# A change to a kernel

A Trainium2 kernel in raw Bass. Each change is traced through the code before it is run; then its result is given, and at the end why.

## The inputs

From the reference program:

~~~python
kernel_name = 'mk_gnn_preln_d4_gnn_r8_c3aec7'
~~~

The reference program's inputs, by name, type and shape:

~~~text
x: float32 [1250, 512]
src: int32 [20000]
dst: int32 [20000]
edge_type_2: int32 [20000]
node_vec1: float32 [1250, 1]
L0_gnn_f_w1: float32 [64, 16]
L0_gnn_f_b1: float32 [16]
L0_gnn_f_w2: float32 [16, 16]
L0_gnn_f_b2: float32 [16]
L0_gnn_s1_w: float32 [4, 16, 512]
L0_gnn_s1_b: float32 [4, 512]
L0_gnn_b1_w: float32 [4, 16, 512]
L0_gnn_b1_b: float32 [4, 512]
L0_gnn_wq: float32 [4, 512, 512]
L0_gnn_bq: float32 [4, 512]
L0_gnn_wk: float32 [4, 512, 512]
L0_gnn_bk: float32 [4, 512]
L0_gnn_wv: float32 [4, 512, 512]
L0_gnn_bv: float32 [4, 512]
L0_gnn_wo: float32 [4, 512, 512]
L0_gnn_bo: float32 [4, 512]
L0_gnn_s2_w: float32 [4, 16, 512]
L0_gnn_s2_b: float32 [4, 512]
L0_gnn_b2_w: float32 [4, 16, 512]
L0_gnn_b2_b: float32 [4, 512]
L0_gnn_m_w1: float32 [4, 512, 512]
L0_gnn_m_b1: float32 [4, 512]
L0_gnn_m_w2: float32 [4, 512, 512]
L0_gnn_m_b2: float32 [4, 512]
L1_gnn_wc: float32 [512, 512]
L1_gnn_wn: float32 [512, 512]
L1_gnn_bias: float32 [512]
L2_gnn_basis1: float32 [30, 512, 512]
L2_gnn_att1: float32 [2, 30]
L2_gnn_gate_w1: float32 [2, 512, 1]
L2_gnn_root1: float32 [512, 512]
L2_gnn_bias1: float32 [512]
L2_gnn_basis2: float32 [30, 512, 512]
L2_gnn_att2: float32 [2, 30]
L2_gnn_gate_w2: float32 [2, 512, 1]
L2_gnn_root2: float32 [512, 512]
L2_gnn_bias2: float32 [512]
L3_gnn_label: int32 [1]
L3_gnn_W1_l: float32 [512, 512]
L3_gnn_W1_r: float32 [512, 512]
L3_gnn_b1: float32 [512]
L3_gnn_W2_l: float32 [512, 512]
L3_gnn_W2_r: float32 [512, 512]
L3_gnn_b2: float32 [512]
~~~

## The kernel

This version passes the check below. Parts that the changes do not touch are left out, as marked.

~~~python
from contextlib import ExitStack
import numpy as np
import concourse.bass as bass
from concourse import mybir
F32, F32R, F16, BF16 = mybir.dt.float32, mybir.dt.float32r, mybir.dt.float16, mybir.dt.bfloat16
I32 = mybir.dt.int32
ALU, ACT, AX = mybir.AluOpType, mybir.ActivationFunctionType, mybir.AxisListType
N, D, E = 1250, 512, 20000
P = 125
T = N // P
KD = D // 128
HEADS, BLOCKS, BASES = 4, 4, 30
DH = D // HEADS
COND, FREQS = 16, 32
# ... lines 15 to 27 left out
BIG = 1.0e30
# ... lines 29 to 36 left out
        self.slot, self.full, self.reuse, self.emptied = slot, full, reuse, emptied
# ... lines 38 to 45 left out
def plan_block(w):
# ... lines 47 to 69 left out
    g["down"] = [w.take() for _ in range(T)]
# ... lines 71 to 81 left out
def plan_post():
    w, g = PostWalk(), {}
    def tiles(*names):
        for name in names:
            g[name] = [w.take() for _ in range(T)]
    def woven(*names):
        for name in names:
            g[name] = []
        for _ in range(T):
            for name in names:
                g[name].append(w.take())
    tiles("beta1")
    woven("mean1", "self1")
    tiles(("msg", 0, 0), ("agg", 0, 0), ("msg", 0, 1), ("agg", 0, 1))
    tiles(("msg", 1, 0), ("agg", 1, 0), ("msg", 1, 1), ("agg", 1, 1))
    tiles(("sage", 0))
    woven(("mean3", 0), ("self3", 0))
    tiles(("sage", 1))
    woven(("mean3", 1), ("self3", 1))
# ... lines 101 to 106 stand in the diff
def plan_scores():
    out, last = [], [None, None]
    def add(kind, h, j):
        s = Score(len(out), kind, h, j, last[len(out) % 2])
        last[s.slot] = s
        out.append(s)
# ... lines 113 to 123 left out
def build(nc, a, out):
    stack = ExitStack()
    with stack:
# ... lines 127 to 131 left out
        mixed_d = nc.dram_tensor("mixed_d", (2, D, D), F32, kind="Internal").ap()
        gate_rows_d = nc.dram_tensor("gate_rows_d", (2, 2, D), F32, kind="Internal").ap()
        ct2_d = nc.dram_tensor("ct2_d", (N, N), F16, kind="Internal").ap()
        crow_d = nc.dram_tensor("crow_d", (N, N), F16, kind="Internal").ap()
        x = sb("x", [P, T, D], F32)
        yT = sb("yT", [128, KD, N], F32)
        big = sb("big", [128, T * D], F32)
        vrow = big[0:P, :].rearrange("p (t d) -> p t d", d=D)
        hidT = big[:, 0:KD * N].rearrange("p (k n) -> p k n", n=N)
        w = [sb(f"w{s}", [128, KD, D], F32) for s in range(3)]
        ident = sb("ident", [128, 128], F32)
        brow = sb("brow", [P, 3, D], F32)
# ... lines 144 to 155 left out
        gate = sb("gate", [P, T, 2], F32)
        ps = stack.enter_context(nc.psum_tensor("ps", [128, 8 * 512], F32))
# ... lines 158 to 239 left out
        ct, typed1, mneg = per_node_rows(F16, 0), per_node_rows(F16, 1), per_node_rows(BF16, 1)
# ... lines 241 to 332 left out
        py = so("py", [P, 2, D], F32)
        pieces = so("pieces", [P, 2, T, D], F32R)
        counts_r = so("counts_r", [P, 2, T, P], F32R)
        ct2 = so("ct2", [P, T, N], F16)
        agg_all = so("agg", [128, T * D], F32)
        agg = agg_all[0:P, :].rearrange("p (t d) -> p t d", d=D)
# ... lines 339 to 341 left out
        mixed = [[big[:, r * KD * D:(r + 1) * KD * D].rearrange("p (k n) -> p k n", n=D) for r in range(2)],
                 [w[0], w[1]]]
        gate_row = [big[0:P, 2 * KD * D:2 * KD * D + 2 * D].rearrange("p (r d) -> p r d", d=D), brow[:, 0:2, :]]
        post_in = sem("post_in")
        pw_in = sem("pw_in")
        ct2_in = sem("ct2_in")
        post_full = sem("post_full")
# ... lines 349 to 353 left out
        mixed_out = sem("mixed_out")
        mixed_in = sem("mixed_in")
        wx_in = sem("wx_in")
        root_in = sem("root_in")
        gate_rows_out = sem("gate_rows_out")
        gate_rows_in = [sem(f"gate_rows_in{b}") for b in range(2)]
# ... lines 360 to 363 left out
        ctr_in = sem("ctr_in")
        ct0_ready = sem("ct0_ready")
# ... lines 366 to 368 left out
        row_ready = sem("row_ready")
        first_piece = sem("first_piece")
        pieces_ready = sem("pieces_ready")
        counts_ready = sem("counts_ready")
        rows3_in = sem("rows3_in")
# ... lines 374 to 376 left out
        mixed_ready = sem("mixed_ready")
        agg_ready = sem("agg_ready")
        pbias_done = sem("pbias_done")
# ... lines 380 to 382 left out
        def _(sp):
# ... lines 384 to 386 left out
            sp.dma_start(att_w[:].rearrange("p r b -> p (r b)"), a["att"][0:2 * BASES].partition_broadcast(128)).then_inc(att_in, 16)
# ... lines 388 to 391 left out
            for layer in range(2):
                for r in range(2):
                    sp.dma_start(gate_rows_d[layer, r, :].rearrange("(k p) -> k p", p=128),
                                 a["gate_w"].rearrange("p (a k r) -> a r k p", a=2, r=2)[layer, r, :, :],
                                 allow_slow_non_contiguous=True).then_inc(gate_rows_out, 16)
            sp.wait_ge(payload_ready, 1)
            sp.dma_start(noise, a["node_vec1"].partition_broadcast(2 * FREQS)).then_inc(phase_ready, 16)
# ... lines 399 to 402 left out
            def load_block(i):
                sp.dma_start(brow[:], a["brow"][i].partition_broadcast(P)).then_inc(blkc_in, 16)
# ... lines 405 to 415 left out
            for i in range(BLOCKS):
# ... lines 417 to 419 left out
                sp.wait_ge(lin_full, g["v"][-1].full)
                load(0, "wo", i)
                sp.wait_ge(lin_full, g["proj"][HEADS - 1][-1].full)
# ... lines 423 to 431 left out
                if i == BLOCKS - 1:
# ... lines 433 to 437 left out
                sp.wait_ge(lin_full, g["out"][HEADS - 1][-1].full)
                if i + 1 < BLOCKS:
# ... lines 440 to 442 left out
                if i + 1 < BLOCKS:
                    basis_chunks(4, EARLY)
                    sp.wait_ge(lin_full, g["up"][-1].full)
                    load(1, "wq", i + 1)
                    sp.wait_ge(lin_full, g["down"][0].full)
                    sp.wait_ge(xbias_done, 2 * i + 2)
                    load_block(i + 1)
                    basis_chunks(EARLY, BASES)
                    sp.wait_ge(lin_full, g["down"][-1].full)
                    load(2, "wk", i + 1)
                else:
                    sp.wait_ge(cw_ready, 2 * BLOCKS + 1)
                    sp.wait_ge(turned_ready, 2 * BLOCKS * T)
                    for j, name in ((0, "wv"), (1, "wq")):
                        sp.dma_start(wx[j], a[name][BLOCKS].rearrange("(k p) n -> p k n", p=128)).then_inc(wx_in, 16)
                    basis_chunks(4, EARLY)
                    sp.wait_ge(xbias_done, 2 * BLOCKS + 1)
                    sp.dma_start(brow[:], a["post_rows"][0:3, :].partition_broadcast(P)).then_inc(post_in, 16)
                    basis_chunks(EARLY, BASES)
                sp.wait_ge(lite_mixed, i + 1)
# ... lines 463 to 481 stand in the diff
            for t in range(T):
                sp.wait_ge(tile_ready, t + 1)
                sp.dma_start(out[t * P:(t + 1) * P, :], x[:, t, :]).then_inc(out_done, 16)
            sp.wait_ge(out_done, 16 * T)
        @block.gpsimd
        def _(pool):
# ... lines 488 to 503 left out
            for half in range(2):
                rows = slice(half * FREQS, (half + 1) * FREQS)
                nc.gpsimd.drain()
                nc.gpsimd.iota(freq[rows, :], pattern=[[0, 1]], base=1, channel_multiplier=1,
                               allow_small_or_imprecise_dtypes=True)
                nc.gpsimd.memset(quarter[rows, :], 0.25 * half)
# ... lines 510 to 551 left out
            for i in range(BLOCKS):
                for half in range(2):
# ... lines 554 to 559 left out
                    nc.gpsimd.tensor_tensor(x[:], x[:], brow[:, 1 + half:2 + half, :].to_broadcast([P, T, D]),
                                            ALU.add).then_inc(xbias_done, 1)
                    if i == BLOCKS - 1 and half:
                        pool.wait_ge(skip_in, 32)
                        pool.wait_ge(xbias_done, 2 * BLOCKS)
# ... lines 565 to 570 left out
                    for h in range(HEADS):
                        for j in range(2 * T):
# ... lines 573 to 578 left out
                                pool.wait_ge(sums_read, at(i, HEADS, h))
                            if j % T == 0:
                                nc.gpsimd.tensor_tensor(pacc[:, c0:c0 + nn], prob[:, n % 3, p0:p0 + nn],
                                                        zcol[0:P, :].to_broadcast([P, nn]), ALU.add).then_inc(psum_done, 1)
                            else:
                                pool.wait_ge(psum_done, at(i, EXPS, n))
# ... lines 585 to 594 stand in the diff
            def matrix(name):
                return a[name].rearrange("(k p) n -> p k n", p=128)
            def count_rows(d):
                return d.rearrange("(t p) n -> p t n", p=P)
# ... lines 599 to 614 stand in the diff
            late_load(w[0][:], matrix("W1_l"), g["msg", 1, 0][-1], pw_in)
            late_load(ct, count_rows(crow_d), g["agg", 1, 0][-1], ctr_in)
# ... lines 617 to 624 stand in the diff
            V = nc.vector
            def statistics(count):
                V.drain()
                for t in range(T):
                    V.bn_stats(stats[:, t % 2, :], x[:, t, :])
                    V.drain()
# ... lines 631 to 648 left out
            V.tensor_tensor(oh, bsum[:].unsqueeze(1).to_broadcast([P, BUCKETS, EC]),
                            bucket_iota[:].unsqueeze(2).to_broadcast([P, BUCKETS, EC]), ALU.is_equal)
            V.drain()
            V.tensor_tensor_scan(incl.rearrange("p b c -> p (b c)"), oh.rearrange("p b c -> p (b c)"),
                                 zero[0:P, :].to_broadcast([P, BUCKETS * EC]), 0.0, ALU.add, ALU.add)
# ... lines 654 to 661 left out
            dve.wait_ge(lin_full, jt.full)
# ... lines 663 to 740 left out
            def cond_low(n):
                (c0, nn), job = COLS[n], cj[n]
                dve.wait_ge(cond_hi, n + 1)
                V.scalar_tensor_tensor(out=condS[64:128, c0:c0 + nn],
                                       in0=ps[64:128, 3072 + 512 * job.slot:3072 + 512 * job.slot + nn],
                                       scalar=fb2[64:128, :], in1=condS[64:128, c0:c0 + nn].bitcast(F32),
                                       op0=ALU.add, op1=ALU.subtract).then_inc(lin_empty[job.slot], 1)
# ... lines 748 to 773 left out
            def add_counts(t):
                if t == 0:
                    dve.wait_ge(bucket_placed, GROUPS)
                V.tensor_tensor(ct[:, t, :], ct[:, t, :], typed1[:, t, :], ALU.add).then_inc(ct_ready, 1)
# ... lines 778 to 813 left out
            for i in range(BLOCKS):
                g = plan_block(walk)
                def low_parts(h, part=None, beside=None):
                    for n in PARTS[part]:
# ... lines 818 to 822 left out
                        V.scalar_tensor_tensor(out=qk_lo[:, h % 2, which, c0:c0 + nn], in0=lin_ps(job, 128, nn),
                                               scalar=bcol[:, which, h:h + 1],
                                               in1=qk_hi[:, h % 2, which, c0:c0 + nn].bitcast(F32),
                                               op0=ALU.add, op1=ALU.subtract).then_inc(lin_empty[job.slot], 1)
                def masked_max(h, j):
# ... lines 828 to 830 left out
                    V.tensor_tensor_reduce(out=score_ps(s.slot), in0=score_ps(s.slot), in1=in_quarters(mneg[:, t, c0:c0 + HALF]),
                                           scale=1.0, scalar=-BIG, op0=ALU.add, op1=ALU.max,
# ... lines 833 to 844 left out
                for t, job in enumerate(g["v"]):
                    if i == 0:
                        mask_row(t)
                    dve.wait_ge(lin_full, job.full)
                    V.tensor_tensor(vrow[:, t, :], lin_ps(job, P, D), brow[:, 0, :], ALU.add).then_inc(lin_empty[job.slot], 1)
# ... lines 850 to 854 left out
                if i:
                    dve.wait_ge(mixed_out, 16 * i)
# ... lines 857 to 864 left out
                def add_out(h, t):
                    job = g["out"][h][t]
                    dve.wait_ge(lin_full, job.full)
                    V.scalar_tensor_tensor(out=x[:, t, :], in0=lin_ps(job, P, D), scalar=rden[:, t:t + 1],
                                           in1=x[:, t, :], op0=ALU.mult, op1=ALU.add).then_inc(lin_empty[job.slot], 1)
                for h in range(HEADS):
                    if h == 1:
                        dve.wait_ge(xbias_done, at(i, 2, 1))
                    for j in range(2 * T):
# ... lines 874 to 878 left out
                        V.scalar_tensor_tensor(out=prob[:, n % 3, 0:nn], in0=prob[:, n % 3, 0:nn], scalar=BIG,
                                               in1=ct[:, t, c0:c0 + nn], op0=ALU.min, op1=ALU.mult).then_inc(prob_ready, 1)
# ... lines 881 to 888 left out
                    dve.wait_ge(lin_full, job.full)
# ... lines 890 to 895 left out
                def mix_lite(b0, b1):
                    for b in range(b0, b1):
                        u = i * BASES + b
                        dve.wait_ge(lite_in[u % 4], 16 * (u // 4 + 1))
                        for r in range(2):
                            scale = att_w[:, r, b:b + 1]
                            if b == 0:
                                V.tensor_scalar(lite_acc[:, r, :], lite_ring[:, u % 4, :], scale, None, ALU.mult)
                            else:
                                V.scalar_tensor_tensor(out=lite_acc[:, r, :], in0=lite_ring[:, u % 4, :], scalar=scale,
                                                       in1=lite_acc[:, r, :], op0=ALU.mult, op1=ALU.add)
                        V.drain().then_inc(lite_used, 1)
                    if b1 == BASES:
# ... lines 909 to 913 left out
                dve.wait_ge(xbias_done, 2 * i + 2 if i + 1 < BLOCKS else 2 * BLOCKS + 1)
                def add_down(t):
                    job = g["down"][t]
                    dve.wait_ge(lin_full, job.full)
                    V.tensor_tensor(x[:, t, :], x[:, t, :], lin_ps(job, P, D), ALU.add).then_inc(lin_empty[job.slot], 1)
                def mix_at(t):
                    late = BASES - EARLY
                    mix_lite(EARLY + late * t // T, EARLY + late * (t + 1) // T)
                if i + 1 < BLOCKS:
# ... lines 923 to 928 left out
                        tile_shift(POST_NORM[NORM1], t)
                    V.drain().then_inc(blk_done, 1)
            g = plan_post()
            units = [0]
            def mix(n):
# ... lines 934 to 944 stand in the diff
                            V.tensor_scalar(acc, ring[u % 3][:], scale, None, ALU.mult)
                        else:
# ... lines 947 to 956 stand in the diff
                    if scale is None:
                        V.tensor_tensor(pieces[:, 1, t, :], post_ps(job, P, D), pieces[:, 0, t, :].bitcast(F32),
                                        ALU.subtract).then_inc(post_empty[job.slot], 1)
                    else:
                        V.scalar_tensor_tensor(out=pieces[:, 1, t, :], in0=post_ps(job, P, D), scalar=scale(t),
# ... lines 962 to 967 stand in the diff
                if scale is None:
                    return V.tensor_tensor(rows[:, t, :], rows[:, t, :], post_ps(job, P, D), ALU.add)
                return V.scalar_tensor_tensor(out=rows[:, t, :], in0=post_ps(job, P, D), scalar=scale, in1=rows[:, t, :],
                                              op0=ALU.mult, op1=ALU.add)
            def gate_logits(layer, t):
                dve.wait_ge(row_ready, T * (NORM2, TURN2)[layer] + t + 1)
                if t == 0:
                    dve.wait_ge(gate_rows_in[layer], 16)
                for r in range(2):
                    V.tensor_tensor_reduce(out=ps[0:P, 0:D], in0=py[:, t % 2, :], in1=gate_row[layer][:, r, :],
                                           scale=1.0, scalar=0.0, op0=ALU.mult, op1=ALU.add,
                                           accum_out=gate[:, t, r:r + 1])
                    last = V.drain()
                last.then_inc(gate_read, 1)
            def gates(layer):
                dve.wait_ge(gate_exp, layer + 1)
                V.tensor_scalar(gate[:], gate[:], 1.0, None, ALU.add)
# ... lines 985 to 992 stand in the diff
                V.drain()
                job = g["self1"][t]
                add_to(x, t, job).then_inc(post_empty[job.slot], 1)
                tile_statistics(t)
                mix(1)
                tile_shift(POST_NORM[NORM2], t)
                if t:
                    gate_logits(0, t - 1)
# ... lines 1001 to 1032 stand in the diff
                V.scalar_tensor_tensor(out=agg[:, t, :], in0=post_ps(job, P, D), scalar=per_in[:, t:t + 1],
                                       in1=brow[:, 0, :], op0=ALU.mult, op1=ALU.add).then_inc(post_empty[job.slot], 1)
                V.drain()
                job = g["self3", 0][t]
# ... lines 1037 to 1043 stand in the diff
                V.drain()
                job = g["self3", 1][t]
                add_to(x, t, job).then_inc(post_empty[job.slot], 1)
                V.drain().then_inc(tile_ready, 1)
        @block.scalar
        def _(act):
            A = nc.scalar
            walk = Walk()
            walk.take(), walk.take()
            hj = [walk.take() for _ in range(3)]
            cj = [walk.take() for _ in range(3)]
            act.wait_ge(consts_set, 1)
            A.activation(typed[:].bitcast(F32), zcol[0:P, :].to_broadcast([P, PLACE]), ACT.Copy).then_inc(places_zeroed, 1)
            for g in range(GROUPS):
# ... lines 1058 to 1061 left out
                if g + 1 < GROUPS:
                    A.activation(carry[:, (g + 1) % 2, :], ident16[:], ACT.Copy, scale=same[0:P, g:g + 1]).then_inc(carry_ready, 1)
                if g == PREP[0]:
                    act.wait_ge(norm_ready, 1)
                    for t in range(T):
                        A.activation(x[:, t, :], x[:, t, :], ACT.Relu, bias=nmr[:, t:t + 1], scale=rstd[:, t:t + 1]).then_inc(x0_ready, 1)
                    act.wait_ge(emb_ready, 1)
                    A.activation(emb, turns, ACT.Sin, scale=6.2831850)
                    A.drain().then_inc(emb_ready, 1)
                if g == PREP[1]:
                    for (c0, nn), job in zip(COLS, hj):
                        act.wait_ge(lin_full, job.full)
                        A.activation(z[:, c0:c0 + nn], lin_ps(job, COND, nn), ACT.Identity, bias=fb1[:]).then_inc(lin_empty[job.slot], 1)
                    A.drain()
                    A.activation(zexp, z, ACT.Exp, scale=-1.0).then_inc(zexp_ready, 1)
                if g in COND_AT:
                    (c0, nn), job = COLS[COND_AT.index(g)], cj[COND_AT.index(g)]
                    act.wait_ge(lin_full, job.full)
                    A.activation(condS[:, c0:c0 + nn], lin_ps(job, 128, nn), ACT.Identity, bias=fb2[:]).then_inc(cond_hi, 1)
            def copy_turned(s):
# ... lines 1082 to 1086 left out
                for t0, nt in ((0, 8), (8, T - 8)):
                    last = A.activation(turned_counts(s)[:, t0 * P:(t0 + nt) * P].rearrange("p (t n) -> p t n", n=P),
                                        src_ps[:, t0 * 128:t0 * 128 + nt * (P + 1)].rearrange("p (t n) -> p t n", n=P + 1)[:, :, 0:P],
                                        ACT.Copy, accum_out=edges_out[:, s, t0 // 8:t0 // 8 + 1])
                last.then_inc(crow_copied, 1)
            def norm(k):
                for t in range(T + 1):
                    if t < T:
# ... lines 1095 to 1097 left out
                        A.activation(xn[:, t % 2, :], x[:, t, :], ACT.Identity, bias=nmr[:, t:t + 1],
                                     scale=rstd[:, t:t + 1]).then_inc(xn_ready, 1)
# ... lines 1100 to 1103 left out
            for i in range(BLOCKS):
                g = plan_block(walk)
                act.wait_ge(blkc_in, at(i, 32, 32))
                def high_parts(h, part=None):
                    for n in PARTS[part]:
                        job = g["proj"][h][n]
                        which, (c0, nn) = n // 3, COLS[n % 3]
                        act.wait_ge(lin_full, job.full)
                        A.activation(qk_hi[:, h % 2, which, c0:c0 + nn], lin_ps(job, 128, nn), ACT.Identity,
                                     bias=bcol[:, which, h:h + 1]).then_inc(hi_ready, 1)
                def max_row(h):
                    for n, job in enumerate(g["mrow"][h]):
                        t0, t1 = 4 * n, min(4 * n + 4, T)
                        act.wait_ge(lin_full, job.full)
# ... lines 1118 to 1120 left out
                def copy_o(h, half):
# ... lines 1122 to 1124 left out
                    if h and half == 0:
                        act.wait_ge(lin_full, g["out"][h - 1][-1].full)
# ... lines 1127 to 1146 left out
                for h in range(HEADS):
                    for j in range(2 * T):
# ... lines 1149 to 1153 left out
                        A.activation(in_quarters(prob[:, n % 3, :]), score_ps(s.slot), ACT.Exp, scale=DH ** -0.5).then_inc(exp_done, 1)
# ... lines 1155 to 1167 left out
                for n, job in enumerate(g["up"]):
                    k, (c0, nn) = n % KD, COLS[n // KD]
                    act.wait_ge(lin_full, job.full)
                    A.activation(hidT[:, k, c0:c0 + nn], lin_ps(job, 128, nn), ACT.Relu,
                                 bias=bcol[:, 2, k:k + 1]).then_inc(lin_empty[job.slot], 1)
                if i + 1 < BLOCKS:
                    norm(2 * i + 2)
            g = plan_post()
            def row(stream, t, src_, func, ready, first):
# ... lines 1177 to 1182 left out
                if stream in POST_NORM:
                    A.activation(py[:, t % 2, :], src_[:, t, :], func, bias=nmr[:, t:t + 1],
                                 scale=rstd[:, t:t + 1]).then_inc(row_ready, 1)
                else:
                    A.activation(py[:, t % 2, :], src_[:, t, :], func).then_inc(row_ready, 1)
            def copy_row(stream, t, to):
                act.wait_ge(rows_turned, T * stream + t + 1)
                A.activation(to[:, :, t * P:(t + 1) * P], turn_ps(t)[:, :, 0:P], ACT.Copy).then_inc(rows_copied, 1)
            converted = []
            def convert_counts(counts, gathers, t):
                n = len(converted)
                if n >= 2:
                    act.wait_ge(post_full, converted[n - 2].full)
                A.activation(counts_r[:, n % 2, :, :], counts[:, :, t * P:(t + 1) * P], ACT.Copy).then_inc(counts_ready, 1)
                converted.append(gathers[t])
            def high_parts_and_counts(jobs, counts, gathers, scale=None, rows=None):
                for t in range(2):
                    convert_counts(counts, gathers, t)
                for t, job in enumerate(jobs):
                    act.wait_ge(post_full, job.full)
                    A.activation(pieces[:, 0, t, :], post_ps(job, P, D), ACT.Copy,
                                 scale=1.0 if scale is None else scale(t)).then_inc(first_piece, 1)
                for t in range(T):
                    if t + 2 < T:
                        convert_counts(counts, gathers, t + 2)
                    if rows is not None:
                        stream, src_, func, ready, first, to = rows
                        row(stream, t, src_, func, ready, first)
                        if t:
                            copy_row(stream, t - 1, to)
                if rows is not None:
                    copy_row(stream, T - 1, to)
            def gate_power(layer):
                act.wait_ge(gate_read, T * (layer + 1))
                A.activation(gate[:].rearrange("p t r -> p (t r)"), gate[:].rearrange("p t r -> p (t r)"), ACT.Exp, scale=-1.0)
                A.drain().then_inc(gate_exp, 1)
                act.wait_ge(gate_ready, layer + 1)
            def normed(stream):
                return tile_norm, T * POST_NORM[stream]
            for t in range(T):
                row(NORM1, t, x, ACT.Relu, *normed(NORM1))
                if t:
                    copy_row(NORM1, t - 1, yT)
            copy_row(NORM1, T - 1, yT)
            act.wait_ge(lite_used, BASES * BLOCKS)
            high_parts_and_counts(g["beta1"], ct, g["mean1"], rows=(NORM2, x, ACT.Relu, *normed(NORM2), yT))
            gate_power(0)
            act.wait_ge(ct0_ready, 1)
            high_parts_and_counts(g["msg", 0, 0], ct, g["agg", 0, 0], lambda t: gate[:, t, 0:1])
            high_parts_and_counts(g["msg", 0, 1], ct2, g["agg", 0, 1], lambda t: gate[:, t, 1:2],
                                  rows=(TURN2, agg, ACT.Relu, agg_ready, 0, hidT))
            gate_power(1)
            high_parts_and_counts(g["msg", 1, 0], ct, g["agg", 1, 0], lambda t: gate[:, t, 0:1])
            high_parts_and_counts(g["msg", 1, 1], ct2, g["agg", 1, 1], lambda t: gate[:, t, 1:2],
                                  rows=(NORM3, x, ACT.Relu, *normed(NORM3), yT))
            act.wait_ge(ctr_in, 16)
            high_parts_and_counts(g["sage", 0], ct, g["mean3", 0], rows=(TURN3, agg, ACT.Tanh, agg_ready, T, hidT))
            high_parts_and_counts(g["sage", 1], ct, g["mean3", 1])
        @block.tensor
        def _(pe):
            mm = nc.tensor.matmul
            walk = Walk()
            def reuse(job):
                if job.reuse is not None:
                    pe.wait_ge(lin_empty[job.slot], job.reuse)
# ... lines 1248 to 1252 left out
            hj = [walk.take() for _ in range(3)]
            cj = [walk.take() for _ in range(3)]
# ... lines 1255 to 1259 left out
            for g in range(GROUPS):
                if g >= 2:
                    pe.wait_ge(run_ready, g - 1)
                for j in range(STEPS):
                    n = g * STEPS + j
                    pe.wait_ge(onehot_ready, n + 1)
                    for c0, nn in WIDE:
                        last = mm(ps[0:P, (g % 2) * 1536 + c0:(g % 2) * 1536 + c0 + nn], onehot_dst[:, g % 2, j, :],
                                  onehot_src[:, n % 4, c0:c0 + nn], start=(j == 0), stop=(g == 0 and j == STEPS - 1))
                    last.then_inc(onehot_used, 1)
                if g:
                    pe.wait_ge(carry_ready, g)
                    pe.wait_ge(run_ready, g)
                    for c0, nn in WIDE:
                        last = mm(ps[0:P, (g % 2) * 1536 + c0:(g % 2) * 1536 + c0 + nn], carry[:, g % 2, :],
                                  run[:, (g - 1) % RUNS, c0:c0 + nn], start=False, stop=True)
                    last.then_inc(group_full, 1)
# ... lines 1277 to 1288 left out
            def turn_counts(s):
# ... lines 1290 to 1292 left out
                for t in range(T):
# ... lines 1294 to 1296 left out
                    last = nc.tensor.transpose(dst_ps[:, c0:c0 + P], ct[:, t, s * P:(s + 1) * P], ident16[:])
                last.then_inc(crow_ps_full, 1)
            def row_product(job, lhs, t, weight):
                reuse(job)
                for k in range(KD):
                    last = mm(lin_ps(job, P, D), lhs[:, k, t * P:(t + 1) * P], weight[:, k, :],
                              start=(k == 0), stop=(k == KD - 1))
                last.then_inc(lin_full, 1)
            def col_product(job, lhs, chunk, weight, m):
                c0, nn = COLS[chunk]
                reuse(job)
                for k in range(KD):
                    last = mm(lin_ps(job, 128, nn), weight[:, k, m * 128:(m + 1) * 128], lhs[:, k, c0:c0 + nn],
                              start=(k == 0), stop=(k == KD - 1))
                last.then_inc(lin_full, 1)
# ... lines 1312 to 1314 left out
            def norm_turn(k, t):
# ... lines 1316 to 1319 left out
                for c in range(KD):
# ... lines 1321 to 1323 left out
                    last = mm(o[:, 0:P], y[:, t % 2, c * 128:(c + 1) * 128], ident[0:P, 0:P], start=False, stop=True)
                last.then_inc(turn_full, 1)
# ... lines 1326 to 1348 left out
            def turn(stream, t):
                n = T * stream + t
                pe.wait_ge(row_ready, n + 1)
                if n >= 2:
                    pe.wait_ge(rows_copied, n - 1)
                for k in range(KD):
                    last = nc.tensor.transpose(turn_ps(t)[:, k, 0:P], py[:, t % 2, k * 128:(k + 1) * 128], ident[0:P, 0:P])
                last.then_inc(rows_turned, 1)
            blocks = [plan_block(walk) for _ in range(BLOCKS)]
            norm_tiles(0, lambda t: None, first_products(0, blocks[0]))
            for i in range(BLOCKS):
# ... lines 1360 to 1375 left out
                def max_scores(h, j):
# ... lines 1377 to 1379 left out
                    for b in range(2):
                        c0 = HALVES[j % 2] + b * QUARTER
                        last = mm(score_ps(s.slot)[:, b, :], qk_hi[:, h % 2, 0, t * P:(t + 1) * P],
                                  qk_hi[:, h % 2, 1, c0:c0 + QUARTER], start=True, stop=True)
                    last.then_inc(score_full, 1)
                def exp_scores(h, j):
# ... lines 1386 to 1388 left out
                    rows = slice(t * P, (t + 1) * P)
                    hi, lo = qk_hi[:, h % 2, :, :], qk_lo[:, h % 2, :, :]
                    for b in range(2):
# ... lines 1392 to 1397 left out
                        last = mm(o, ones_r[:, 0:P], mrow[:, cols], start=False, stop=True)
                    last.then_inc(score_full, 1)
                def weighted_values(h, j):
# ... lines 1401 to 1404 left out
                    for b in range(2):
                        last = mm(o_halves[:, b, :], vrow[:, t, h * DH:(h + 1) * DH],
                                  prob[:, n % 3, b * QUARTER:(b + 1) * QUARTER],
                                  start=(t == 0), stop=(t == T - 1))
                    last.then_inc(pv_done, 1)
                def max_row(h):
                    pe.wait_ge(neg_max_ready, at(i, HEADS, h + 1))
                    for n, job in enumerate(g["mrow"][h]):
                        reuse(job)
                        tiles = range(4 * n, min(4 * n + 4, T))
                        for t in tiles:
                            last = mm(lin_ps(job, 1, P + 1, (t - 4 * n) * (P + 1)), nmx[:, t:t + 1], ident_r[:],
                                      start=True, stop=True)
                        last.then_inc(lin_full, 1)
# ... lines 1419 to 1443 left out
                for h in range(HEADS):
# ... lines 1445 to 1469 left out
                    for t in range(T):
                        last = mm(lin_ps(job, P, 1, t), pacc[:, t * P:(t + 1) * P], ones_f[0:P, 0:1], start=True, stop=True)
                    last.then_inc(lin_full, 1)
# ... lines 1473 to 1502 left out
            def post_product(job, lhs, t, weight):
                post_reuse(job)
                for k in range(KD):
                    last = mm(post_ps(job, P, D), lhs[:, k, t * P:(t + 1) * P], weight[:, k, :],
                              start=(k == 0), stop=(k == KD - 1))
                last.then_inc(post_full, 1)
            def products(name, lhs, weight, stream, first_late):
                for t, job in enumerate(g[name]):
# ... lines 1511 to 1513 left out
                    if stream is not None and t < 2 and T + t - 2 >= first_late:
                        turn(stream, T + t - 2)
            gathered = [0]
            def gather(job, t, first, self_=None):
                post_reuse(job)
                if self_ is not None:
                    lhs, weight = self_
                    for k in range(KD):
# ... lines 1522 to 1524 left out
                pe.wait_ge(counts_ready, gathered[0])
                for k in range(T):
                    if t == 0:
                        pe.wait_ge(pieces_ready, first + k + 1)
                    for piece in range(2):
                        last = mm(post_ps(job, P, D), counts_r[:, slot, k, :], pieces[:, piece, k, :],
                                  start=(self_ is None and k == 0 and piece == 0), stop=(k == T - 1 and piece == 1))
                last.then_inc(post_full, 1)
            pe.wait_ge(wx_in, 32)
            products("beta1", yT, wx[0], NORM1, T - 2)
            for t in range(T):
                gather(g["mean1"][t], t, 0)
                post_product(g["self1"][t], yT, t, wx[1])
                if t:
                    turn(NORM2, t - 1)
            for layer, lhs in ((0, yT), (1, hidT)):
                if layer == 0:
# ... lines 1542 to 1550 stand in the diff
                        if r and layer == 0 and t:
                            turn(TURN2, t - 1)
                        if r and layer and t >= 2:
                            turn(NORM3, t - 2)
            pe.wait_ge(pw_in, 64)
            products(("sage", 0), yT, w[0], NORM3, T - 2)
            for t in range(T):
                gather(g["mean3", 0][t], t, 5 * T)
                post_product(g["self3", 0][t], yT, t, w[1])
                if t:
                    turn(TURN3, t - 1)
            products(("sage", 1), hidT, w[2], TURN3, T - 1)
            pe.wait_ge(pw_in, 80)
            for t in range(T):
                gather(g["mean3", 1][t], t, 6 * T)
                post_product(g["self3", 1][t], hidT, t, w[0])
def kernel(**inputs):
# ... lines 1568 to 1574 left out
    cw_stack = np.zeros((BLOCKS + 1, 2, 128, 2, D), np.float32)
    for r in range(0, 128, 32):
# ... lines 1577 to 1579 left out
        for k, m in enumerate(("s1", "b1", "s2", "b2")):
# ... lines 1581 to 1612 left out
~~~

## The check

Each version is built for the chip and then run in the instruction-level simulator with its race detector on. The run must end, and the outputs must be finite and agree with the reference within bounds. A version can fail by a data race, a semaphore race, a deadlock, NaN or inf, wrong values, a read of memory that it has not written, or a refusal by the build. The simulator fills memory that was never written with NaN and refuses most reads of bytes that still belong to an earlier tile.

## Change 1, to the kernel above

~~~diff
--- before.py
+++ after.py
@@ -101,6 +101,8 @@
     return g
 NORM1, NORM2, TURN2, NORM3, TURN3 = range(5)
 POST_NORM = {NORM1: 2 * BLOCKS, NORM2: 2 * BLOCKS + 1, NORM3: 2 * BLOCKS + 2}
+MIX = ([(n, (0, 1)) for n in range(80)] + [(n, (0,)) for n in range(80, BASES * KD)]
+       + [(n, (1,)) for n in range(80, BASES * KD)])
 class Score:
     def __init__(self, n, kind, h, j, before):
         self.n, self.slot, self.kind, self.h, self.j, self.before = n, n % 2, kind, h, j, before
@@ -463,19 +465,22 @@
                 sp.dma_start(mixed_d[:, i * 128:(i + 1) * 128, :].rearrange("r p n -> p r n"), lite_acc).then_inc(mixed_out, 16)
             g = plan_post()
             sp.wait_ge(blk_done, 2)
-            sp.dma_start(w[2][:], a["wk"][BLOCKS].rearrange("(k p) n -> p k n", p=128)).then_inc(root_in, 16)
             sp.dma_start(att_w[:].rearrange("p r b -> p (r b)"), a["att"][2 * BASES:].partition_broadcast(128)).then_inc(att_in, 16)
-            sp.wait_ge(mixed_out, 16 * BLOCKS)
-            for r in range(2):
-                sp.dma_start(mixed[0][r], mixed_d[r, :, :].rearrange("(k p) n -> p k n", p=128)).then_inc(mixed_in, 16)
-            sp.wait_ge(gate_rows_out, 64)
-            sp.dma_start(gate_row[0], gate_rows_d[0, :, :].partition_broadcast(P)).then_inc(gate_rows_in[0], 16)
-            for n in range(BASES * KD):
-                b, k = n // KD, n % KD
+            for n, (chunk, _) in enumerate(MIX):
+                b, k = chunk // KD, chunk % KD
+                if n == 6:
+                    sp.wait_ge(gate_rows_out, 64)
+                    sp.dma_start(gate_row[0], gate_rows_d[0, :, :].partition_broadcast(P)).then_inc(gate_rows_in[0], 16)
+                if n in (10, 14):
+                    r = (n - 10) // 4
+                    sp.wait_ge(mixed_out, 16 * BLOCKS)
+                    sp.dma_start(mixed[0][r], mixed_d[r, :, :].rearrange("(k p) n -> p k n", p=128)).then_inc(mixed_in, 16)
+                if n == 18:
+                    sp.dma_start(w[2][:], a["wk"][BLOCKS].rearrange("(k p) n -> p k n", p=128)).then_inc(root_in, 16)
                 if n >= 3:
                     sp.wait_ge(basis_used, n - 2)
                 sp.dma_start(ring[n % 3][:], a["basis2"][b, k * 128:(k + 1) * 128, :]).then_inc(basis_in[n % 3], 16)
-            sp.wait_ge(pbias_done, 2)
+            sp.wait_ge(pbias_done, T)
             sp.dma_start(brow[:, 2, :], a["post_rows"][4, :].partition_broadcast(P)).then_inc(rows3_in, 16)
             sp.wait_ge(gate_read, 2 * T)
             sp.dma_start(brow[:, 0, :], a["post_rows"][3, :].partition_broadcast(P)).then_inc(rows3_in, 16)
@@ -585,10 +590,6 @@
                                 nc.gpsimd.tensor_tensor(pacc[:, c0:c0 + nn], pacc[:, c0:c0 + nn], prob[:, n % 3, p0:p0 + nn],
                                                         ALU.add).then_inc(psum_done, 1)
             g = plan_post()
-            def add_bias(rows, row, read):
-                pool.wait_ge(row_ready, read)
-                nc.gpsimd.tensor_tensor(x[:], x[:], rows[:, row:row + 1, :].to_broadcast([P, T, D]),
-                                        ALU.add).then_inc(pbias_done, 1)
             def late_load(dst_, src_, job, signal):
                 pool.wait_ge(post_full, job.full)
                 nc.gpsimd.dma_start(dst_, src_).then_inc(signal, 16)
@@ -599,16 +600,8 @@
             tile_powers(POST_NORM[NORM1])
             pool.wait_ge(mixed_out, 16 * BLOCKS)
             pool.wait_ge(blk_done, 2)
-            nc.gpsimd.dma_start(ct2[:], count_rows(ct2_d)).then_inc(ct2_in, 16)
-            pool.wait_ge(post_in, 16)
-            add_bias(brow, 0, T)
+            late_load(ct2[:], count_rows(ct2_d), g["beta1"][-1], ct2_in)
             tile_powers(POST_NORM[NORM2])
-            pool.wait_ge(post_full, g["mean1"][-1].full)
-            pool.wait_ge(ct2_in, 16)
-            for t in range(T):
-                nc.gpsimd.tensor_tensor(ct[:, t, :], ct[:, t, :], ct2[:, t, :], ALU.subtract)
-            nc.gpsimd.drain().then_inc(ct0_ready, 1)
-            add_bias(brow, 2, 2 * T)
             late_load(w[2][:], matrix("root2"), g["agg", 0, 0][-1], pw_in)
             pool.wait_ge(agg_ready, 1)
             nc.gpsimd.dma_start(gate_row[1], gate_rows_d[1, :, :].partition_broadcast(P)).then_inc(gate_rows_in[1], 16)
@@ -617,8 +610,6 @@
             late_load(w[2][:], matrix("W2_l"), g["agg", 1, 0][-1], pw_in)
             late_load(w[1][:], matrix("W1_r"), g["msg", 1, 1][-1], pw_in)
             tile_powers(POST_NORM[NORM3])
-            pool.wait_ge(rows3_in, 32)
-            add_bias(brow, 2, 4 * T)
             late_load(w[0][:], matrix("W2_r"), g["sage", 0][-1], pw_in)
         @block.vector
         def _(dve):
@@ -934,11 +925,12 @@
                 for _ in range(n):
                     u = units[0]
                     units[0] += 1
-                    b, k = u // KD, u % KD
+                    chunk, relations = MIX[u]
+                    b, k = chunk // KD, chunk % KD
                     if u == 0:
                         dve.wait_ge(att_in, 32)
                     dve.wait_ge(basis_in[u % 3], 16 * (u // 3 + 1))
-                    for r in range(2):
+                    for r in relations:
                         acc = mixed[1][r][:, k, :]
                         scale = att_w[:, r, b:b + 1]
                         if b == 0:
@@ -947,10 +939,13 @@
                             V.scalar_tensor_tensor(out=acc, in0=ring[u % 3][:], scalar=scale, in1=acc,
                                                    op0=ALU.mult, op1=ALU.add)
                     V.drain().then_inc(basis_used, 1)
-                    if u == BASES * KD - 1:
+                    if u in (BASES * KD - 1, len(MIX) - 1):
                         V.drain().then_inc(mixed_ready, 1)
             split = [0]
-            def split_rows(jobs, scale, extra):
+            def add_row(row, t, read):
+                dve.wait_ge(row_ready, read + t + 1)
+                return V.tensor_tensor(x[:, t, :], x[:, t, :], brow[:, row, :], ALU.add)
+            def split_rows(jobs, scale, extra, beside=None):
                 for t, job in enumerate(jobs):
                     split[0] += 1
                     dve.wait_ge(first_piece, split[0])
@@ -962,6 +957,8 @@
                                                in1=pieces[:, 0, t, :].bitcast(F32), op0=ALU.mult,
                                                op1=ALU.subtract).then_inc(post_empty[job.slot], 1)
                     V.drain().then_inc(pieces_ready, 1)
+                    if beside is not None:
+                        beside(t)
                     mix(extra)
             def add_to(rows, t, job, scale=None):
                 dve.wait_ge(post_full, job.full)
@@ -985,8 +982,9 @@
                 V.drain()
                 V.reciprocal(gate[:], gate[:])
                 V.drain().then_inc(gate_ready, 1)
-            split_rows(g["beta1"], None, 1)
-            dve.wait_ge(pbias_done, 1)
+            dve.wait_ge(post_in, 16)
+            split_rows(g["beta1"], None, 1, lambda t: add_row(0, t, 0))
+            V.drain()
             for t in range(T):
                 job = g["mean1"][t]
                 add_to(x, t, job, per_out[:, t:t + 1]).then_inc(post_empty[job.slot], 1)
@@ -1001,32 +999,42 @@
                 mix(1)
             gate_logits(0, T - 1)
             gates(0)
+            def one_relation(t):
+                if t == 0:
+                    dve.wait_ge(counts_ready, T)
+                    dve.wait_ge(ct2_in, 16)
+                last = V.tensor_tensor(ct[:, t, :], ct[:, t, :], ct2[:, t, :], ALU.subtract)
+                if t == T - 1:
+                    last.then_inc(ct0_ready, 1)
             for r in range(2):
-                split_rows(g["msg", 0, r], lambda t: gate[:, t, r:r + 1], 1)
+                split_rows(g["msg", 0, r], lambda t: gate[:, t, r:r + 1], 1, None if r else one_relation)
                 for t, job in enumerate(g["agg", 0, r]):
                     if r == 0:
                         dve.wait_ge(post_full, job.full)
                         V.tensor_tensor(agg[:, t, :], post_ps(job, P, D), brow[:, 1, :], ALU.add).then_inc(post_empty[job.slot], 1)
-                        mix(5)
+                        mix(4)
                     else:
                         add_to(agg, t, job).then_inc(post_empty[job.slot], 1)
                         V.drain().then_inc(agg_ready, 1)
-                        mix(2)
+                        mix(3)
                         if t:
                             gate_logits(1, t - 1)
             gate_logits(1, T - 1)
             gates(1)
-            dve.wait_ge(pbias_done, 2)
             for r in range(2):
-                split_rows(g["msg", 1, r], lambda t: gate[:, t, r:r + 1], 0)
+                split_rows(g["msg", 1, r], lambda t: gate[:, t, r:r + 1], 0 if r else 2,
+                           None if r else lambda t: add_row(2, t, T).then_inc(pbias_done, 1))
+                V.drain()
                 for t, job in enumerate(g["agg", 1, r]):
                     add_to(x, t, job).then_inc(post_empty[job.slot], 1)
-                    if r:
+                    if r == 0:
+                        mix(2)
+                    else:
                         tile_statistics(t)
                         tile_shift(POST_NORM[NORM3], t)
                 V.drain()
             dve.wait_ge(rows3_in, 32)
-            split_rows(g["sage", 0], None, 0)
+            split_rows(g["sage", 0], None, 0, lambda t: add_row(2, t, 3 * T))
             for t in range(T):
                 job = g["mean3", 0][t]
                 dve.wait_ge(post_full, job.full)
@@ -1037,7 +1045,6 @@
                 add_to(agg, t, job).then_inc(post_empty[job.slot], 1)
                 V.drain().then_inc(agg_ready, 1)
             split_rows(g["sage", 1], None, 0)
-            dve.wait_ge(pbias_done, 3)
             for t in range(T):
                 job = g["mean3", 1][t]
                 add_to(x, t, job, per_in[:, t:t + 1]).then_inc(post_empty[job.slot], 1)
@@ -1542,9 +1549,10 @@
                     pe.wait_ge(mixed_in, 32)
                     pe.wait_ge(root_in, 16)
                 else:
-                    pe.wait_ge(mixed_ready, 1)
                     pe.wait_ge(pw_in, 16)
                 for r in range(2):
+                    if layer:
+                        pe.wait_ge(mixed_ready, r + 1)
                     products(("msg", layer, r), lhs, mixed[layer][r], (NORM2, TURN2)[layer] if r == 0 else None, T - 1)
                     for t, job in enumerate(g["agg", layer, r]):
                         gather(job, t, T * (1 + 2 * layer + r), (lhs, w[2]) if r == 0 else None)
~~~

### Trace

1. The diff, hunk by hunk.
 - MIX: a new list of (chunk, relations) pairs.
 - SP: att_w stays first. gate_row[0] moves to n=6, mixed[0][r] to n=10 and 14, and w[2] to n=18. The ring loop runs over MIX, and pbias_done is awaited at T.
 - Pool: add_bias and the ct-minus-ct2 loop with its ct0_ready increment go. ct2 is loaded after beta1's last product.
 - Pool, later: the rows3_in wait and the third add_bias go.
 - DVE mix: it indexes MIX, and mixed_ready is raised twice.
 - DVE add_row is new, and split_rows gains `beside`.
 - DVE beta1: add_row(0) runs beside the split.
 - DVE layers: one_relation writes ct and raises ct0_ready, the mix counts change, and add_row(2) raises pbias_done.
 - DVE tail: the pbias_done 3 wait goes.
 - PE: mixed_ready is awaited at r+1 in layer 1.

2. Does the number of mix calls match MIX? T=10, KD=4 and BASES=30 give 80+40+40 = 160 entries.
 - Calls: beta1 10; the mean1 loop has mix(1) twice per tile, 20, total 30.
 - msg 0,0 adds 10 and agg 0,0 adds 4*10, total 80. msg 0,1 adds 10 and agg 0,1 adds 3*10, total 120.
 - msg 1,0 adds 2*10 and agg 1,0 adds 2*10, total 160.
 The counts agree, and no index passes the end.

3. Is each relation complete at its signal? Units 0..79 write both relations, 80..119 relation 0, and 120..159 relation 1. mixed_ready becomes 1 at u=119 and 2 at u=159. `mixed[1]` is `[w[0], w[1]]`, so units 120..159 write w[1] only. The late load of W1_l into w[0] after msg 1,0 does not meet them, and W1_r into w[1] follows msg 1,1. For b=0, chunks 0..3 initialise both accumulators. This part closes.

4. Could SP stall with its loads moved into the ring loop? n=0..2 go at once, n=6 is reached after basis_used 3, and n=18 after `basis_used, 15`. DVE has done units 0..9 in beta1 and unit 13 by gate_logits(0, 0), so gate_row[0] is issued in time. By the end of mean1 it has done 30 units, none needing mixed_in or root_in. PE's `mixed_in, 32` and `root_in, 16` can therefore be met. The big buffer is still protected by blk_done 2, and mixed_d by mixed_out 64. Ring slot n%3 is rewritten only after basis_used n-2, whose unit has passed its basis_in wait.

5. Is brow still safe? Row 0 is read by add_row(0) during beta1. Pool overwrites rows 0:2 only after agg_ready 1, which follows a later DVE drain. Row 2 is read by ten add_row(2) instructions, each raising pbias_done, and SP waits for 10 before loading row 4 there. The sage split comes after DVE's `rows3_in, 32`. No unordered access appears.

6. Are the x updates ordered? add_row(0, t, 0) waits for row_ready t+1, so ACT's NORM1 read of that tile is finished. A `V.drain()` follows before add_to on x. In layer 1 the wait is T+t+1, which covers the NORM2 reads, and in sage 3T+t+1 covers NORM3. A drain stands between each stage and add_to in the printed layer loops. This closes.

7. Now ct. one_relation waits at t=0 for `counts_ready, T`. ACT's beta1 call converts ten tiles of ct for mean1, giving 10, so reading the old ct is finished. It also waits for ct2_in 16, whose load starts after `g["beta1"][-1]`. Both are reachable. The increment is attached only to the tile 9 subtraction, but the preceding drains in split_rows cover tiles 0..8, and the skill page "PSUM — Partial Sum Buffer" of the Trainium skill has VectorE's queue as strict FIFO with engine-attached updates firing on completion. As an ordering of data it is sound.

8. When can the tile 9 subtraction run? The call is `split_rows(g["msg", 0, r], ..., None if r else one_relation)`, so it runs inside the split for r=0. Each trip of split_rows first executes `dve.wait_ge(first_piece, split[0])`, and only later `beside(t)`. After beta1, split[0] is 10. The trip for msg 0,0 t=0 thus waits for first_piece 11, and ct0_ready is raised only after the trip t=9 has waited for 20.

9. Who raises first_piece from 10 to 11? Only ACT's `high_parts_and_counts` for msg 0,0 does, through `.then_inc(first_piece, 1)`. ACT's stream, untouched by the diff, reads `gate_power(0)`, then `act.wait_ge(ct0_ready, 1)`, then `high_parts_and_counts(g["msg", 0, 0], ct, ...)`. Before that wait first_piece has had exactly beta1's ten increments. The wait precedes both the conversions and the first pieces.

10. Is there another source of ct0_ready? The old one was Pool's `nc.gpsimd.drain().then_inc(ct0_ready, 1)`, removed here. The only printed increment now is in one_relation at t == T-1, and ct0_ready is declared beside ctr_in for this use. A left-out line raising it would belong to some earlier stage, while the value awaited is 1 and the printed producer gives that 1. So ACT waits for DVE at t=9 and DVE waits for ACT at t=0.

11. Does the order of earlier work let both engines reach these points? DVE's gates(0) waits for gate_exp 1, which gate_power(0) raises, and ACT waits for gate_ready 1, which gates(0) raises; both pass. PE then fills the post slots of msg 0,0 and stops for want of post_empty or pieces_ready. Pool stops at late_load of root2 after agg 0,0, and SP stops in the ring loop for basis_used. Nothing can release the pair.

12. Weighing: the mix schedule, ring, brow and x changes hold by the printed lines. The cycle ct0_ready (ACT before msg 0,0) against first_piece 11 (DVE before the first subtraction) is met on every schedule, and no data fault was found ahead of it. The forecast is that the kernel stops at the start of layer 0's first relation.

Verdict before the run: it deadlocks (chance of passing: 3 in 100).

### Result

The version deadlocked.

~~~text
DeadlockException: Deadlock detected!
simulate(): machine quiescent with 22 timeline(s) still parked — deadlock:
  Core 0: DVE waits for ACT, ACT waits for DVE.
  Core 0: DVE is stuck at I-8590 (TensorScalarPtr, kernel.py:956): first_piece (Sem202) is 10 and must be >= 11. ACT I-12230 (Activation, kernel.py:1210) would add 1, but comes 3 instructions after I-12225, where ACT is stuck; 59 more instructions would add to it.
  Core 0: ACT is stuck at I-12225 (EventSemaphore, just before kernel.py:1203): ct0_ready (Sem195) is 0 and must be >= 1. DVE I-8666 (TensorTensor, kernel.py:1006) would add 1, but comes 57 instructions after I-8590, where DVE is stuck.
  Core 0: SP is stuck at I-498 (DMACopy, kernel.py:482): basis_used (Sem199) is 30 and must be >= 31. DVE I-8598 (Drain, just before kernel.py:956) would add 1, but comes 6 instructions after I-8590, where DVE is stuck; 129 more instructions would add to it.
  Core 0: PE is stuck at I-22726 (Matmult, kernel.py:1513): post_empty0 (Sem171) is 6 and must be >= 7. DVE I-8590 (Tenso
~~~

## Trying a fix

Steps 8 and 9 found it: DVE stands at `first_piece` 10 of 11 and ACT at `ct0_ready` 0 of 1. SP's `basis_used` and PE's `post_empty0` (cut there) follow. All ten subtractions must precede the first split of layer 0, then a drain must signal.

~~~diff
--- before.py
+++ after.py
@@ -1000,13 +1000,11 @@
             gate_logits(0, T - 1)
             gates(0)
-            def one_relation(t):
-                if t == 0:
-                    dve.wait_ge(counts_ready, T)
-                    dve.wait_ge(ct2_in, 16)
-                last = V.tensor_tensor(ct[:, t, :], ct[:, t, :], ct2[:, t, :], ALU.subtract)
-                if t == T - 1:
-                    last.then_inc(ct0_ready, 1)
+            dve.wait_ge(counts_ready, T)
+            dve.wait_ge(ct2_in, 16)
+            for t in range(T):
+                V.tensor_tensor(ct[:, t, :], ct[:, t, :], ct2[:, t, :], ALU.subtract)
+            V.drain().then_inc(ct0_ready, 1)
             for r in range(2):
-                split_rows(g["msg", 0, r], lambda t: gate[:, t, r:r + 1], 1, None if r else one_relation)
+                split_rows(g["msg", 0, r], lambda t: gate[:, t, r:r + 1], 1)
                 for t, job in enumerate(g["agg", 0, r]):
                     if r == 0:
~~~

The subtractions now need only ten `counts_ready`, raised in ACT's beta1 call, and the `ct2` load after beta1, so `ct0_ready` rises without `first_piece` 11. The drain replaces those that stood between the tiles in `split_rows`. The mix total stays 160. The remaining risk is a fault in the later stages that the deadlock hid, such as the moved `brow`, `w` or `x` accesses; the printed waits order them, so passing is likely. Chance of passing: 86 in 100.

The patched version passed the check.

The run confirms that the pair no longer blocks and that the check finds no fault behind it; a chip was not tried. The patch cures the fault. "must precede the first split" is too strong: only ACT's conversions read `ct`, so ACT's wait could stand after its first pieces, if the two conversions that `high_parts_and_counts` makes before them moved behind the wait too. Nor must a drain signal: an increment on each of the ten subtractions, with ACT waiting for 10, would order the same. Given up is the subtraction beside the split of layer 0's first relation.

## Why change 1 failed

The rule comes from the code: each engine's stream runs in order, and each held the increment that the other awaited. In the passing kernel Pool subtracted after mean1's last product, which needs no `first_piece` beyond beta1's ten, so no cycle arose. The waits are real semaphore waits, so a chip would hang too (not run); the Trainium skill's "Debugging Trainium Hangs" lists unsatisfiable semaphore waits as a cause.

The trace in hindsight. Steps 8 to 10 decided it, and the message confirms them.

Step 1 is false in "att_w stays first": the w[2] load stood first, and the att_w load comes first only because that load moved. This has no part in the deadlock.

Step 4 is false in "unit 13 by gate_logits(0, 0)": beta1 gives units 0..9, the t = 0 trip 10 and 11, the t = 1 trip 12 before `gate_logits(0, t - 1)`; unit 13 follows it. Units 0..12 are enough, since SP issues the gate_row[0] load at n = 6 before that trip's wait, so of `basis_used` it needs only the 3 of n = 5.

Step 10 argued about a possible left-out increment of `ct0_ready`; the message settles it, naming only I-8666. Step 11 left PE's stop open between `post_empty` and `pieces_ready`; the message gives `post_empty0`. SP's stop on `basis_used` is confirmed. Step 12 said that the mix schedule, ring, brow and x changes hold; the patched version keeps them and passed.

To carry over. When work that raises a semaphore moves into another engine's stream, list the waits that come ahead of the increment there. Check that none needs, directly or through other engines, an increment which the engine that awaits this semaphore makes only after that wait.
